# A change to a kernel

A Trainium2 kernel in raw Bass. Each change is traced through the code before it is run; then its result is given, and at the end why.

## The inputs

From the reference program:

~~~python
kernel_name = 'mk_seq_postln_d2_jaxref_r4_7ae0bc'
~~~

The reference program's inputs, by name, type and shape:

~~~text
L0_attn_x: float32 [2, 1024, 512]
L0_attn_cos: float32 [1024, 32]
L0_attn_sin: float32 [1024, 32]
L0_attn_Wq: float32 [512, 512]
L0_attn_Wk: float32 [512, 512]
L0_attn_Wv: float32 [512, 512]
L0_attn_Wo: float32 [512, 512]
L0_ffn_gate_up_packed: int32 [2816, 64]
L0_ffn_gate_up_scales: float16 [4, 2816]
L0_ffn_down_packed: int32 [512, 176]
L0_ffn_down_scales: float16 [11, 512]
L1_attn_Wq: float32 [32, 512]
L1_attn_Wk: float32 [32, 512]
L1_attn_Wog: float32 [512, 512]
L1_attn_Wig: float32 [512, 512]
L1_attn_Wo: float32 [512, 512]
L1_attn_g_norm_w: float32 [512]
L1_ffn_router_weight: float32 [512]
L1_ffn_router_bias: float32 [1]
L1_ffn_w1: float32 [512, 2048]
L1_ffn_b1: float32 [2048]
L1_ffn_w2: float32 [2048, 512]
L1_ffn_b2: float32 [512]
~~~

## The kernel

This version passes the check below. Parts that the changes do not touch are left out, as marked.

~~~python
from contextlib import ExitStack
import concourse.bass as bass
from concourse import mybir
F32 = mybir.dt.float32
F32R = mybir.dt.float32r
F16 = mybir.dt.float16
I32 = mybir.dt.int32
U16 = mybir.dt.uint16
ALU = mybir.AluOpType
ACT = mybir.ActivationFunctionType
AX = mybir.AxisListType
ds = bass.ds
P = 128
NB = 2
T = 1024
C = 512
KC = C // P
BLK = 512
TB = BLK // P
NBLK = NB * T // BLK
HEADS = 16
DH = C // HEADS
# ... lines 23 to 53 left out
class Constants:
    def __init__(self, nc, ctx):
        def sb(name, shape, dt=F32):
            return ctx.enter_context(nc.sbuf_tensor(name, shape, dt))
        self.ident = sb("ident", [P, P])
        self.ones = sb("ones", [P, P])
        self.before = sb("before", [P, P])
        self.head_mask = sb("head_mask", [P, P])
        self.upto = sb("upto", [P, P])
# ... lines 63 to 95 left out
class Carried:
    def __init__(self, nc, ctx):
        self.nc = nc
        size = 202 * 1024 + 64
        self.at = aligned(nc.sbuf_base)
        ctx.enter_context(nc.sbuf_tensor("arena", [P, size // 4], F32))
        self.ps = ctx.enter_context(nc.psum_tensor("ps", [P, 8, 512], F32))
        put = self.put
# ... lines 104 to 117 left out
    def put(self, name, shape, at, dt=F32):
        return self.nc.alloc_sbuf_tensor_at(name, shape, dt, offset=self.at + int(at * 1024))
def linear_attention(nc, x_in, xT, wT, gu_packed, gu_scales, dn_packed, dn_scales, dn_parts, carried, const):
    ctx, sems = ExitStack(), []
    ctx.callback(clear_semaphores, nc, sems)
    with ctx:
        def sb(name, shape, dt=F32):
            return ctx.enter_context(nc.sbuf_tensor(name, shape, dt))
        def sem(name):
            sems.append(nc.alloc_semaphore(name))
            return sems[-1]
        put = carried.put
# ... lines 130 to 170 left out
        ps = carried.ps
        KV, SMALL, PROJ, GROUP, ROWS_T = 0, 1, 4, 4, 0
# ... lines 173 to 188 left out
        s_xtl = sem("a_xt_lo_done")
# ... lines 190 to 227 left out
        s_qh = sem("a_q_hi_done")
        s_ql = sem("a_q_lo_done")
        s_y = sem("a_out_projected")
        s_r = sem("a_residual_added")
# ... lines 232 to 235 left out
        s_ft = sem("a_ffn_xt_transposed")
# ... lines 237 to 249 left out
        def _(sp):
# ... lines 251 to 267 left out
            def rows_of(n, tiles, s):
                first, last = TB * n + tiles[0], TB * n + tiles[-1] + 1
# ... lines 270 to 312 left out
        def _(act):
            def x_high(n):
# ... lines 315 to 317 left out
                cols = slice(2 * P, BLK) if n == 0 else slice(0, BLK)
# ... lines 319 to 433 left out
        def _(dve):
# ... lines 435 to 440 left out
            def x_low(n):
                dve.wait_ge(s_xth, n + 1)
                cols = slice(2 * P, BLK) if n == 0 else slice(0, BLK)
# ... lines 444 to 470 left out
            def kv_blocks(b):
                sums = ps[:, KV, 0:KC * (DH + 1)].rearrange("p (g e) -> p g e", g=KC)
                mask = const.head_mask[:, :].rearrange("p (h e) -> p h e", e=DH)
# ... lines 474 to 641 left out
        def _(pe):
# ... lines 643 to 646 left out
            def tile_kv(b, n, weights=(WK, WV)):
                i = NT * b + n
                h, t = n // TB, n % TB
                bank = PROJ + 2 * (n % 2)
# ... lines 651 to 805 left out
class FinishRows:
    def __init__(self, nc, x, y, junk, const, sb, sem):
        self.x, self.y, self.junk, self.const = x, y, junk, const
# ... lines 809 to 816 left out
        self.s_ye = sem("y_copied")
# ... lines 818 to 820 left out
        self.s_r = sem("fresidual_added")
# ... lines 822 to 848 left out
    def statistics(self, dve, b, t):
        dve.wait_ge(self.s_r, TB * b + t + 1)
# ... lines 851 to 854 left out
    def variance(self, dve, b):
# ... lines 856 to 860 left out
        dve.tensor_scalar(self.var[:, :], self.mv[:, :, 1], LN_EPS, None, ALU.add).then_inc(self.s_var, 1)
    def inverse_std(self, pool, b):
        pool.wait_ge(self.s_var, b + 1)
        pool.tensor_tensor(self.rstd[:, :], self.var[:, :], self.const.minus_half[:, :], ALU.pow).then_inc(self.s_rstd, 1)
# ... lines 865 to 871 left out
    def normalise(self, dve, b, t):
# ... lines 873 to 875 left out
        dve.tensor_scalar(x[:, t, :], x[:, t, :], self.mv[:, t, 0:1], self.rstd[:, t:t + 1], ALU.subtract,
                          ALU.mult).then_inc(self.s_out, 1)
HALF = 64
DK = 32
# ... lines 880 to 885 left out
def feed_forward_to_end(nc, carried, dn_packed, dn_parts, wqkT, wogT, wigT, woT, norm_w, router_w, router_b, x3, score,
# ... lines 887 to 889 left out
    with ctx:
        def sb(name, shape, dt=F32):
            return ctx.enter_context(nc.sbuf_tensor(name, shape, dt))
        def sem(name):
            sems.append(nc.alloc_semaphore(name))
            return sems[-1]
        WQK, WIG, WOG, WO = range(4)
        NW = 4
        REP = P // DK
        w_cols = [P, C, C, C]
        put = carried.put
# ... lines 901 to 906 left out
        acc = [[put(f"acc{part}_{i}", [P, BLK], 160 + 4 * part + 2 * i) for i in range(2)] for part in range(2)]
# ... lines 908 to 920 left out
        o_hi = put("o_hi", [P, KC, BLK], 132, F32R)
        o_lo = put("o_lo", [P, KC, BLK], 140, F32R)
        o_f = put("o_f", [P, KC, BLK], 160)
# ... lines 924 to 935 stand in the diff
        soft = put("soft", [P, TB, REP, DK], 194)
        decay = put("decay", [P, 4, TB, DK], 196)
        qx, qs, kx, ks = (put(name, [P, TB, DK], 198 + i / 2) for i, name in enumerate(("qx", "qs", "kx", "ks")))
        k_pair = put("k_pair", [P, TB, 2, DK], 200)
        q_pair = put("q_pair", [P, TB, 2, DK], 201)
# ... lines 941 to 972 left out
        scores = [put("scores0", [P, T], 152), put("scores1", [P, T], 104)]
# ... lines 974 to 985 left out
        row = [sb(f"row{b}", [P, NT8], I32) for b in range(NB)]
# ... lines 987 to 994 left out
        p_st = put("p_st", [P, 2, 6], 150 + 4 / 8)
        p_mv = [put(f"p_mv{i}", [P, 2, 2], 150 + (5 + i) / 8) for i in range(2)]
        p_var = [put(f"p_var{i}", [P, 2], 150 + (7 + i) / 8) for i in range(2)]
# ... lines 998 to 1004 stand in the diff
        LATE_Y = 1
        s_nw = sem("norm_w_loaded")
# ... lines 1007 to 1013 left out
        s_xtl = sem("bxt_lo_done")
# ... lines 1015 to 1026 left out
        s_sp = sem("softplus_done")
        s_sum = sem("gate_sums_done")
        s_dec = sem("decays_done")
# ... lines 1030 to 1043 stand in the diff
        s_ott = sem("o_transposed")
        s_oh = sem("o_hi_done")
        s_ol = sem("o_lo_done")
        s_of = sem("o_joined")
        s_go = sem("go_done")
        s_sg = sem("gsilu_done")
# ... lines 1050 to 1056 left out
        s_r = sem("gresidual_added")
# ... lines 1058 to 1129 left out
        rows = FinishRows(nc, x, y_sb, f_junk, const, sb, sem)
        block = ctx.enter_context(nc.Block())
        LAST = NBLK - 1
# ... lines 1133 to 1138 left out
            return NBLK if j == FRONT_X else None
        def unit(b, j, part):
            return 2 * (IT * b + j) + part
# ... lines 1142 to 1162 stand in the diff
        routed = score[:, TB:TB + NB * NT8]
        def raw(n):
            w = m_raw[n % SLOTS][:, :, :]
# ... lines 1166 to 1174 left out
        def _(sp):
# ... lines 1176 to 1189 left out
            sp.dma_start(w_raw[WQK][:, :, 0:2 * DK], wqkT).then_inc(s_w[WQK], 16)
            sp.dma_start(w_raw[WQK][:, :, 2 * DK:P], wqkT).then_inc(s_w[WQK], 16)
# ... lines 1192 to 1203 left out
            def chunk(n):
# ... lines 1205 to 1208 left out
                elif n == 2:
                    sp.wait_ge(s_su, TB * NBLK)
# ... lines 1211 to 1249 left out
        def _(act):
            def weight_high(i):
                act.wait_ge(s_w[i], 32 if i == WQK else 16)
                act.activation(w_hi[i][:, :, :], w_raw[i][:, :, :], ACT.Copy).then_inc(s_wh, 1)
            def x_high(k, c):
                act.wait_ge(s_tp, KC * (k - 1) + c + 1)
                act.activation(xt_hi[k % 2][:, c, :], ps[:, x_bank(k, c), :], ACT.Copy).then_inc(s_xth, 1)
# ... lines 1257 to 1262 left out
            def first_group(b, j, part):
# ... lines 1264 to 1269 left out
                act.activation(acc[part][u // 2 % 2][:, :], ps[:, FG, :], ACT.Copy, scale=gu_scale[:, part * IT + j, 0:1]).then_inc(s_g0, 1)
# ... lines 1271 to 1276 left out
            def f_high(k):
                act.wait_ge(s_h, k + 1)
                act.wait_ge(s_dn, max(0, k - HS + 1))
                act.activation(f_hi[k % HS][:, :], f_sg[k % 2][:, :], ACT.Copy).then_inc(s_hh, 1)
            def take_qk(n):
                act.wait_ge(s_qk, n + 1)
                act.wait_ge(s_sum, n)
                act.activation(qk_f[:, :], ps[:, qk_bank(n), :], ACT.Copy).then_inc(s_qkf, 1)
            def take_first_tokens():
                act.wait_ge(s_tok, 1)
                act.activation(first_tokens[:, :, :], ps[:, token_bank(0), :].rearrange("p (t f) -> p t f", t=TB)[:, :, 0:2 * DK],
                               ACT.Copy).then_inc(s_tkc, 1)
            def exponentials(n):
                act.wait_ge(s_qx, n + 1)
                act.activation(kx[:, :, :], tokens(n)[:, :, DK:2 * DK], ACT.Exp, scale=-1.0).then_inc(s_ke, 1)
                act.activation(qx[:, :, :], qx[:, :, :], ACT.Exp).then_inc(s_qe, 1)
            def softplus(n):
                act.wait_ge(s_ks, n + 1)
                act.activation(kx[:, :, :], ks[:, :, :], ACT.Exp).then_inc(s_k2, 1)
                act.wait_ge(s_k2, n + 1)
                act.wait_ge(s_tok, n + 1)
                act.activation(soft[:, :, :, :], kx[:, :, :].unsqueeze(2).to_broadcast([P, TB, REP, DK]), ACT.Ln, bias=1.0).then_inc(s_sp, 1)
            def decays(n):
                act.wait_ge(s_sum, n + 1)
                act.wait_ge(s_s, TB * n)
                act.activation(decay[:, :, :, :].rearrange("p a t d -> p (a t d)"), ps[:, qk_bank(n), :], ACT.Exp, scale=-1.0)
                act.activation(grow[:, :, :].rearrange("p t d -> p (t d)"), ps[:, qk_bank(n), 0:P], ACT.Exp)
                act.activation(dec[:, :], ps[:, token_bank(n), D_COL:D_COL + TB], ACT.Exp, scale=-1.0).then_inc(s_dec, 1)
            def take_pairs(n, t):
# ... lines 1306 to 1309 left out
                if i >= 2:
                    act.wait_ge(s_o, i - 1)
                act.activation(pair_t[t % 2][:, :, :].rearrange("d a n -> d (a n)"), ps[0:2 * DK, feature_bank(n, t), 0:2 * P], ACT.Copy).then_inc(s_pt, 1)
            def take_queries(n, t):
                i = TB * n + t
                act.wait_ge(s_ftt, i + 1)
                if n:
# ... lines 1317 to 1336 stand in the diff
                act.wait_ge(s_pl, KC * n)
                if i == 0:
                    act.wait_ge(rows.s_ss, TB * NBLK)
                if n >= 2:
                    act.wait_ge(s_rms, n - 1)
                act.activation(junk_a[:, :], o_tok[:, :], ACT.Square, accum_out=ss[n % 2][:, t:t + 1]).then_inc(s_ss, 1)
            def o_high(n, t):
# ... lines 1344 to 1347 left out
                act.activation(o_hi[:, :, t * P:(t + 1) * P], ps[:, OT, :].rearrange("p (m n) -> p m n", m=KC), ACT.Copy).then_inc(s_oh, 1)
            def silu(n, m):
# ... lines 1350 to 1354 left out
                elif m == 2:
                    act.wait_ge(s_o, TB * n + TB)
# ... lines 1357 to 1359 left out
                act.activation(sg[m][:, :], ps[:, gate_bank(n, m), :], ACT.Silu).then_inc(s_sg, 1)
            def fold_norm_w(chunks_of_c):
                act.wait_ge(s_nw, 16)
                act.wait_ge(s_w[WO], 16)
                for c in chunks_of_c:
                    act.activation(w_hi[WO][:, c, :], w_raw[WO][:, c, :], ACT.Copy, scale=nw[:, c:c + 1]).then_inc(s_fold, 1)
            def p_high(n, m):
                act.wait_ge(s_p, KC * n + m + 1)
                act.wait_ge(s_y, TB * n)
                act.activation(p_hi[:, m, :], sg[m][:, :], ACT.Copy).then_inc(s_ph, 1)
            def upper_half(n):
# ... lines 1371 to 1384 left out
                act.activation(m_hi[n][:, :, :], raw(n), ACT.Copy).then_inc(m_wh, 1)
# ... lines 1386 to 1389 left out
            def take_scores(b, bank):
                act.wait_ge(s_bc, b + 1)
                act.activation(scores[b][:, :].rearrange("p (a n) -> p a n", a=2), ps[:, bank:bank + 2, :], ACT.Copy).then_inc(s_sb, 1)
            def selected_high(b):
                for c in range(KC):
                    act.wait_ge(m_tp, KC * b + c + 1)
                    act.activation(mxt_hi[:, c, :], ps[:, H + c, :], ACT.Copy).then_inc(m_xth, 1)
            for b in range(NBLK):
                for j in range(IT):
# ... lines 1399 to 1420 left out
                    else:
                        act.activation(late_y[:, :], ps[:, LATE_Y, :], ACT.Copy).then_inc(s_ly, 1)
# ... lines 1423 to 1439 left out
            rows.take(act, LAST, 0, ps[:, FY, :], s_dn)
            for n in range(NBLK):
                for t in range(TB):
# ... lines 1443 to 1445 left out
                    if n == 0 and t == 0:
                        for u in range(1, TB):
                            rows.take(act, LAST, u, ps[:, FY + u, :], s_dn)
# ... lines 1449 to 1454 left out
                    elif n == 0 and t == 1:
                        rows.squares(act, LAST, range(2, TB))
                    elif n == 0 and t == 2:
# ... lines 1458 to 1464 stand in the diff
                        square_o(n, t - 1)
                    if n == 0 and t == 3:
                        take_qk(1)
# ... lines 1468 to 1487 left out
                silu(n, 1)
                if n < LAST:
                    decays(n + 1)
# ... lines 1491 to 1497 stand in the diff
                    take_pairs(n + 1, 0)
                p_high(n, 3)
            upper_half(2)
# ... lines 1501 to 1504 left out
            for b in range(NB):
                if b:
                    selected_high(b)
                for j in range(FT + 1):
                    if j < FT:
# ... lines 1510 to 1516 left out
                        act.activation(h_hi[j % HS][:, :], h[j % 2][:, :], ACT.Copy).then_inc(m_hh, 1)
                    if b == 0 and j == 2:
                        pair_weights(1)
                        take_scores(1, MY + 2)
# ... lines 1521 to 1526 left out
            for t in range(TB - 1):
# ... lines 1528 to 1530 left out
                act.activation(m_shift[:, t:t + 1], m_neg[:, t:t + 1], ACT.Copy, scale=m_rstd[:, t:t + 1]).then_inc(m_sf, 1)
# ... lines 1532 to 1535 left out
        def _(dve):
            def x_low(k, c):
                dve.wait_ge(s_xth, KC * (k - 1) + c + 1)
                dve.tensor_tensor(xt_lo[k % 2][:, c, :], ps[:, x_bank(k, c), :], xt_hi[k % 2][:, c, :].bitcast(F32), ALU.subtract).then_inc(s_xtl, 1)
# ... lines 1540 to 1545 left out
            def late_rows(u):
                r = x[LAST][:, TB - 1, :]
                if u == 12:
                    r = x[LAST][:, TB - 2, :]
                    dve.tensor_scalar(r, r, carried.last_mv[:, 0:1], carried.last_rstd[:, :], ALU.subtract, ALU.mult).then_inc(s_late, 1)
                elif u == 9:
                    dve.wait_ge(s_ly, 1)
                    dve.tensor_tensor(r, late_y[:, :], r, ALU.add).then_inc(s_late, 1)
# ... lines 1554 to 1556 left out
                elif u == 11:
# ... lines 1558 to 1561 left out
                    dve.tensor_scalar(carried.late_var[:, :], carried.late_mv[:, 1:2], LN_EPS, None, ALU.add).then_inc(s_late, 1)
                elif u == 15:
                    dve.wait_ge(s_lrstd, 1)
                    dve.tensor_scalar(r, r, carried.late_mv[:, 0:1], carried.late_rstd[:, :], ALU.subtract, ALU.mult).then_inc(s_late, 1)
# ... lines 1566 to 1570 left out
            def groups(b, j, part):
                u = unit(b, j, part)
                a = acc[part][u // 2 % 2]
                for c in range(1, KC):
# ... lines 1575 to 1579 left out
                    dve.scalar_tensor_tensor(out=a[:, :], in0=ps[:, FG + c, :], scalar=gu_scale[:, part * IT + j, c:c + 1],
                                             in1=a[:, :], op0=ALU.mult, op1=ALU.add).then_inc(s_acc, 1)
            def weight_low(i):
                dve.wait_ge(s_wh, i + 1)
                dve.tensor_tensor(w_lo[i][:, :, :], w_raw[i][:, :, :], w_hi[i][:, :, :].bitcast(F32), ALU.subtract).then_inc(s_wl, 1)
# ... lines 1585 to 1591 left out
            def q_shift(n):
# ... lines 1593 to 1596 left out
                dve.tensor_reduce(q_max[:, :], tokens(n)[:, :, 0:DK], AX.X, ALU.max).then_inc(s_qm, 1)
                dve.wait_ge(s_qm, n + 1)
                dve.tensor_tensor(qx[:, :, :], tokens(n)[:, :, 0:DK], q_max[:, :].unsqueeze(2).to_broadcast([P, TB, DK]),
                                  ALU.subtract).then_inc(s_qx, 1)
            def k_plus_one(n):
                dve.wait_ge(s_ke, n + 1)
                dve.tensor_scalar(kx[:, :, :], kx[:, :, :], 1.0, None, ALU.add).then_inc(s_k1, 1)
            def k_inverse(n):
                dve.wait_ge(s_k1, n + 1)
                dve.reciprocal(ks[:, :, :], kx[:, :, :]).then_inc(s_ks, 1)
# ... lines 1607 to 1609 left out
            def q_normalise(n):
                dve.wait_ge(s_qe, n + 1)
                dve.tensor_reduce(q_sum[:, :], qx[:, :, :], AX.X, ALU.add).then_inc(s_qn, 1)
# ... lines 1613 to 1615 left out
                dve.tensor_tensor(qs[:, :, :], qx[:, :, :], q_inv[:, :].unsqueeze(2).to_broadcast([P, TB, DK]), ALU.mult).then_inc(s_qn, 1)
# ... lines 1617 to 1620 left out
            def copies(v):
                return v.unsqueeze(2).to_broadcast([P, TB, REP, DK])
            def key_pairs(n):
                dve.wait_ge(s_dec, n + 1)
                dve.wait_ge(s_qn, 3 * n + 3)
                dve.wait_ge(s_su, TB * n)
                dve.tensor_tensor(k_pair[:, :, 0, :], ks[:, :, :], grow[:, :, :], ALU.mult)
                dve.tensor_tensor(k_pair[:, :, 1, :], ks[:, :, :], decay[:, 1, :, :], ALU.mult)
            def query_pairs(n):
                for a in range(2):
                    half = slice(a * HALF, (a + 1) * HALF)
                    dve.tensor_tensor(q_pair[half, :, a, :], qs[half, :, :], decay[half, 0, :, :], ALU.mult)
# ... lines 1633 to 1652 stand in the diff
                if i >= 2:
# ... lines 1654 to 1677 stand in the diff
                dve.tensor_tensor(o_lo[:, :, t * P:(t + 1) * P], ps[:, OT, :].rearrange("p (m n) -> p m n", m=KC),
                                  o_hi[:, :, t * P:(t + 1) * P].bitcast(F32), ALU.subtract).then_inc(s_ol, 1)
            def mean_square(n):
                dve.wait_ge(s_ss, TB * n + TB)
                dve.wait_ge(s_rms, n)
                dve.tensor_scalar(ms[:, :], ss[n % 2][:, :], 1.0 / C, GLA_EPS, ALU.mult, ALU.add).then_inc(s_ms, 1)
            def gated(n, m):
                k = KC * n + m
                dve.wait_ge(s_sg, k + 1)
                dve.wait_ge(s_of, TB * n + TB)
                dve.tensor_tensor(sg[m][:, :], sg[m][:, :], o_f[:, m, :], ALU.mult).then_inc(s_p, 1)
            def last_p_low(m):
                dve.wait_ge(s_ph, KC * LAST + m + 1)
                dve.tensor_tensor(p_lo[:, m, :], sg[m][:, :], p_hi[:, m, :].bitcast(F32), ALU.subtract).then_inc(s_pll, 1)
            def residual(n, t):
# ... lines 1693 to 1696 left out
                dve.scalar_tensor_tensor(out=x[n][:, t, :], in0=ps[:, y_bank(n, t), :], scalar=rms[n % 2][:, t:t + 1], in1=x[n][:, t, :],
                                         op0=ALU.mult, op1=ALU.add).then_inc(s_r, 1)
                dve.wait_ge(s_r, i + 1)
                dve.memset(filler[:, :], 0.0)
                dve.bn_stats(st[:, t, :], x[n][:, t, :]).then_inc(s_st, 1)
            def variance(n):
# ... lines 1703 to 1707 left out
                dve.tensor_scalar(var[:, :], mv[:, :, 1], LN_EPS, None, ALU.add).then_inc(s_var, 1)
            def normalise(n):
                dve.wait_ge(s_rstd, n + 1)
                for t in range(TB):
                    dve.tensor_scalar(x[n][:, t, :], x[n][:, t, :], mv[:, t, 0:1], rstd[:, t:t + 1], ALU.subtract,
                                      ALU.mult).then_inc(s_out, 1)
            def router(n):
                dve.wait_ge(s_out, TB * n + TB)
                dve.wait_ge(s_sc, n)
                if n == 0:
                    dve.wait_ge(s_rw, 32)
                    dve.wait_ge(rows.s_r, TB * NBLK)
                elif n == 2:
                    dve.wait_ge(s_cnt, 3 * NT8 - 1)
                for t in range(TB):
                    dve.wait_ge(s_dot, TB * n + t)
                    dve.tensor_tensor_reduce(out=router_junk[:, :], in0=x[n][:, t, :], in1=rw_sb[:, :], scale=1.0, scalar=0.0,
                                             op0=ALU.mult, op1=ALU.add, accum_out=dot[:, t:t + 1]).then_inc(s_dot, 1)
                dve.wait_ge(s_dot, TB * n + TB)
                dve.tensor_scalar(score[:, TB + TB * n:TB + TB * (n + 1)], dot[:, :], rb_sb[:, 0:1], None, ALU.add).then_inc(s_sc, 1)
            def lower_half(n):
                dve.wait_ge(m_wh, n + 1)
                dve.tensor_tensor(m_lo[n][:, :, :], raw(n), m_hi[n][:, :, :].bitcast(F32), ALU.subtract).then_inc(m_wl, 1)
            def diagonals(b):
# ... lines 1732 to 1738 left out
                dve.tensor_tensor(diag[b][:, :, :], const.ident[:, :].unsqueeze(1).to_broadcast([P, NT8, P]),
                                  routed[:, tiles].unsqueeze(2).to_broadcast([P, NT8, P]), ALU.mult).then_inc(s_diag, 1)
# ... lines 1741 to 1785 left out
            def selected_residual(b):
# ... lines 1787 to 1789 left out
                for t in range(TB):
                    dve.wait_ge(m_b2, 2 * TB * b + t + 1)
                    dve.scalar_tensor_tensor(out=xsel[b][:, t, :], in0=b2_sb[:, :], scalar=sel[b][:, t, 1:2], in1=xsel[b][:, t, :],
                                             op0=ALU.mult, op1=ALU.add).then_inc(m_b2, 1)
            def add_outputs(b):
                for t in range(TB):
                    dve.wait_ge(m_yt, TB * b + t + 1)
                    dve.wait_ge(m_b2, 2 * TB * b + TB + t + 1)
                    dve.scalar_tensor_tensor(out=xsel[b][:, t, :], in0=ps[:, MY + t, :], scalar=sel[b][:, t, 1:2], in1=xsel[b][:, t, :],
                                             op0=ALU.mult, op1=ALU.add).then_inc(m_r, 1)
# ... lines 1800 to 1802 left out
            def finish_selected(t):
# ... lines 1804 to 1806 left out
                dve.scalar_tensor_tensor(out=x_, in0=ps[:, MY + t, :], scalar=sel[1][:, t, 1:2], in1=x_, op0=ALU.mult, op1=ALU.add).then_inc(m_r, 1)
# ... lines 1808 to 1815 left out
                dve.tensor_scalar(m_var[:, t:t + 1], m_mv[:, t, 1:2], LN_EPS, None, ALU.add).then_inc(m_vr, 1)
                if t < TB - 1:
                    dve.tensor_scalar(m_neg[:, t:t + 1], m_mv[:, t, 0:1], -1.0, None, ALU.mult).then_inc(m_ng, 1)
            def normalise_selected(t):
                x_ = xsel[1][:, t, :]
                dve.wait_ge(m_rs, t + 2)
                dve.tensor_scalar(x_, x_, m_mv[:, t, 0:1], m_rstd[:, t:t + 1], ALU.subtract, ALU.mult).then_inc(m_out, 1)
            dve.memset(counts[:, 1, :], 0.0).then_inc(s_czero, 1)
            for b in range(NBLK):
                for j in range(IT):
# ... lines 1826 to 1847 left out
                    elif b < LAST:
                        if j == ROWS - 1:
                            rows.mean_square(dve, b - 1)
                        elif ROWS <= j < IT - 1:
                            rows.step(dve, b - 1, 2 * (j - ROWS) + 1)
                    elif j >= ROWS_LAST:
                        rows.step(dve, b - 1, 2 * (j - ROWS_LAST) + 1)
# ... lines 1855 to 1862 left out
                    elif b == LAST and j == FRONT_SUMS + 1:
                        key_copies(0)
                        rows.mean_square(dve, b - 1)
            weight_low(WIG)
            for c in range(KC):
# ... lines 1868 to 1879 stand in the diff
                    if n == 0 and t == 3:
                        weight_low(WOG)
                    if n == 1:
                        rows.add_residual(dve, LAST, t)
# ... lines 1884 to 1887 left out
                    if n == 0 and t == 1:
                        rows.mean_square(dve, LAST)
                    if n == LAST:
                        rank(0, 2 + t)
                if n == 1:
                    rows.variance(dve, LAST)
# ... lines 1894 to 1959 left out
            for b in range(NB):
                first, behind = ((0, PLAIN_0), (PLAIN_0, NPL))[b]
# ... lines 1962 to 1979 left out
        def _(pool):
# ... lines 1981 to 2109 left out
            for b in range(NB):
                for j in range(FT):
# ... lines 2112 to 2115 left out
                    pool.tensor_tensor(h_lo[j % HS][:, :], h[j % 2][:, :], h_hi[j % HS][:, :].bitcast(F32), ALU.subtract).then_inc(m_hl, 1)
# ... lines 2117 to 2125 left out
        def _(pe):
# ... lines 2127 to 2131 left out
            def project(b, j, part):
# ... lines 2133 to 2135 left out
                for c in range(KC):
                    if xn is not None:
                        pe.wait_ge(s_xtl, KC * (xn - 1) + c + 1)
# ... lines 2139 to 2147 left out
                    pe.matmul(ps[:, FG + c, :], gu_val[:, o, c, :], xt_hi[b % 2][:, c, :], start=True, stop=False)
                    pe.matmul(ps[:, FG + c, :], gu_val[:, o, c, :], xt_lo[b % 2][:, c, :], start=False, stop=True).then_inc(s_gu, 1)
            def down_tiles(k, tiles):
# ... lines 2151 to 2157 left out
                for t in tiles:
                    if k == 0 and t == LATE_Y:
                        pe.wait_ge(s_ly, 1)
                    if j == 0 and b:
                        pe.wait_ge(rows.s_ye, TB * (b - 1) + t + 1)
# ... lines 2163 to 2165 left out
                    ins.then_inc(s_dn, 1)
            def transpose_x(k, c):
                if k == NBLK + 1:
# ... lines 2169 to 2185 stand in the diff
                    bank_left(unit(LAST, FRONT_QK, 1), 0)
                for c in range(KC):
                    ins = three_products(pe, ps[:, qk_bank(n), :], w_hi[WQK][:, c, :], w_lo[WQK][:, c, :], xt_hi[n % 2][:, c, :], xt_lo[n % 2][:, c, :],
                                         c == 0, c == KC - 1)
# ... lines 2190 to 2196 stand in the diff
                    ins = pe.transpose(ps[:, token_bank(n), t * P:(t + 1) * P], qk_f[:, t * P:(t + 1) * P], const.ident[:, :])
                ins.then_inc(s_tok, 1)
            def gate_sums(n):
# ... lines 2200 to 2203 left out
                for a, m in enumerate((const.within, const.to_half, const.upto, const.before)):
                    pe.matmul(ps[:, qk_bank(n), a * P:(a + 1) * P], m[:, :], soft[:, :, 0, :], start=True, stop=True)
                for t in range(TB):
                    ins = pe.matmul(ps[:, token_bank(n), D_COL + t:D_COL + t + 1], soft[:, t, :, :].rearrange("p r d -> p (r d)"),
                                    const.ones[:, 0:1], start=True, stop=True)
                ins.then_inc(s_sum, 1)
            def transpose_features(n, t):
# ... lines 2211 to 2217 stand in the diff
                elif i == 1:
                    pe.wait_ge(rows.s_ye, TB * NBLK)
                F = feature_bank(n, t)
                pe.transpose(ps[0:2 * DK, F, 0:P], k_pair[:, t, :, :].rearrange("p a d -> p (a d)"), const.ident[:, :])
                pe.transpose(ps[0:2 * DK, F, P:2 * P], q_pair[:, t, :, :].rearrange("p a d -> p (a d)"), const.ident[:, :])
                pe.transpose(ps[:, F, 2 * P:3 * P], q_state[:, t, :, :].rearrange("p r d -> p (r d)"), const.ident[:, :]).then_inc(s_ftt, 1)
# ... lines 2224 to 2250 stand in the diff
                pe.wait_ge(s_ot, i + 1)
                pe.wait_ge(s_ol, i)
                for m in range(KC):
                    ins = pe.transpose(ps[:, OT, m * P:(m + 1) * P], o_tok[:, m * P:(m + 1) * P], const.ident[:, :])
                ins.then_inc(s_ott, 1)
            def gate_x(n, m, chunks_of_c=range(KC)):
                k = KC * n + m
                if n == 0:
                    if m == 0:
                        pe.wait_ge(s_wl, 2)
                    if m < 3:
# ... lines 2262 to 2275 stand in the diff
            def gate_o(n, m):
                if m == 0:
                    pe.wait_ge(s_ol, TB * n + TB)
# ... lines 2279 to 2295 left out
                if c == KC - 1:
                    ins.then_inc(s_y, 1)
            def out_bank_left(n, t):
# ... lines 2299 to 2307 stand in the diff
            def selected_transposes(b):
                pe.wait_ge(s_sel, 16 * TB * (b + 1))
                if b == 0:
                    pe.wait_ge(s_ol, TB * NBLK)
                    pe.wait_ge(s_ot, TB * NBLK)
                    pe.wait_ge(s_s, TB * NBLK)
                for c in range(KC):
                    if b:
                        pe.wait_ge(m_g, FT * b - KC + c + 1)
                    for t in range(TB):
                        ins = pe.transpose(ps[:, H + c, t * P:(t + 1) * P], xsel[b][:, t, c * P:(c + 1) * P], const.ident[:, :])
# ... lines 2319 to 2331 left out
            def down(b, j):
# ... lines 2333 to 2337 left out
                if b == 0 and j == 0:
                    pe.wait_ge(s_sb, NB)
                    pe.wait_ge(s_r, TB * NBLK)
# ... lines 2341 to 2356 left out
                if j == FT - 1:
                    ins.then_inc(m_yt, 1)
            def broadcast_scores(b, bank):
# ... lines 2360 to 2366 stand in the diff
                    ins = pe.matmul(ps[:, bank + a, :], const.ones[:, :], diag[b][:, 4 * a:4 * a + 4, :].rearrange("p a n -> p (a n)"),
                                    start=True, stop=True)
                ins.then_inc(s_bc, 1)
# ... lines 2370 to 2395 left out
            for c in range(KC):
                transpose_x(NBLK + 1, c)
            down_tiles(IT * NBLK - 1, range(TB))
# ... lines 2399 to 2408 stand in the diff
                        gate_x(0, t)
                    else:
                        project_qk(1)
# ... lines 2412 to 2430 left out
                if n < LAST:
                    gate_sums(n + 1)
                if n:
# ... lines 2434 to 2440 stand in the diff
            for t in range(2):
                out_bank_left(LAST, t)
                project_chunks(LAST, t, range(KC - 1))
# ... lines 2444 to 2450 left out
            broadcast_scores(1, MY + 2)
# ... lines 2452 to 2472 left out
def transformer_two_layers(nc, x, xT, wqT, wkT, wvT, woT, gu_packed, gu_scales, dn_packed, dn_scales,
# ... lines 2474 to 2481 left out
    with ExitStack() as ctx:
        const = Constants(nc, ctx)
        score = ctx.enter_context(nc.sbuf_tensor("score", [P, TB + NB * NT8], F32))
        carried = Carried(nc, ctx)
        linear_attention(nc, tiles(x), contracted(xT), [contracted(w) for w in (wkT, wvT, wqT, woT)],
                         gu_packed.rearrange("(k w) o -> w k o", w=P // NIB), gu_scales, dn_packed, dn_scales, dn_parts, carried, const)
# ... lines 2488 to 2528 left out
~~~

## The check

Each version is built for the chip and then run in the instruction-level simulator with its race detector on. The run must end, and the outputs must be finite and agree with the reference within bounds. A version can fail by a data race, a semaphore race, a deadlock, NaN or inf, wrong values, a read of memory that it has not written, or a refusal by the build. The simulator fills memory that was never written with NaN and refuses most reads of bytes that still belong to an earlier tile.

## Change 1, to the kernel above

~~~diff
--- before.py
+++ after.py
@@ -924,12 +924,11 @@
         p_hi = put("p_hi", [P, KC, BLK], 168, F32R)
         p_lo = put("p_lo", [P, KC, BLK], 176, F32R)
         q_state = put("q_state", [P, TB, REP, DK], 72)
-        k_end = put("k_end", [P, TB, REP, DK], 74)
+        k_end = put("k_end", [P, TB, DK], 74)
         pair_t = [put(f"pair_t{i}", [2 * DK, 2, P], 84 + i) for i in range(2)]
-        q_parts = [put(f"q_parts{i}", [P, P], 102 + i / 2, F32R) for i in range(2)]
+        q_rows = [put(f"q_rows{i}", [P, P], 102 + i / 2) for i in range(2)]
         at = [put(f"gat{i}", [P, P], 103 + i / 2) for i in range(2)]
-        state = [put(f"state{i}", [P, C], 104 + 2 * i) for i in range(2)]
-        s_parts = [put(f"s_parts{i}", [P, C], 148 + 2 * i, F32R) for i in range(2)]
+        state = [put(f"state{i}", [P, P], 104 + i / 2) for i in range(2)]
         o_tok = put("o_tok", [P, C], 184)
         qk_f = put("qk_f", [P, BLK], 194)
         first_tokens = put("first_tokens", [P, TB, 2 * DK], 192)
@@ -998,7 +997,7 @@
         p_rstd = [put(f"p_rstd{i}", [P, 2], 150 + (9 + i) / 8) for i in range(2)]
         m_filler = sb("mfiller", [P, 1])
         ps = carried.ps
-        G, Y, F, A, O, S, OT = 0, 2, 3, 4, 5, 6, 7
+        Y, F, TOK, AS, BC, OT = 1, 3, 4, 5, 6, 7
         D_COL = 128
         MY, H = 0, 4
         FY, FG = 0, 4
@@ -1030,14 +1029,11 @@
         s_ft = sem("features_ready")
         s_ftt = sem("features_transposed")
         s_pt = sem("pairs_taken")
-        s_qh = sem("q_parts_hi_done")
-        s_ql = sem("q_parts_lo_done")
+        s_qt = sem("queries_taken")
         s_a = sem("scores_done")
         s_at = sem("scores_masked")
         s_su = sem("state_update_done")
         s_s = sem("state_ready")
-        s_sh = sem("state_hi_done")
-        s_sl = sem("state_lo_done")
         s_o = sem("o_done")
         s_ot = sem("o_taken")
         s_ss = sem("o_squares_summed")
@@ -1142,21 +1138,21 @@
         def qk_bank(n):
             return F if n else FG
         def token_bank(n):
-            return A if n else FG + 1
+            return TOK if n else FG + 1
         def tokens(n):
             if n == 0:
                 return first_tokens[:, :, :]
             return ps[:, token_bank(n), :].rearrange("p (t f) -> p t f", t=TB)[:, :, 0:2 * DK]
         def gate_bank(n, m):
-            return {2: Y, 3: S}.get(m, G + m) if n == 0 else G + m % 2
+            return (0, 1, 2, AS)[m] if n == 0 else (1, 0, 1, 2)[m]
+        def out_at(n, j):
+            return (4 + 2 * (j % 2), slice((j // 2) * P, (j // 2 + 1) * P)) if n == 0 else (2 * j, slice(0, P))
         def feature_bank(n, t):
             return OT if n == 0 and t == 0 else F
         def y_bank(n, t):
-            return (Y, F if n == LAST else G + 1)[t % 2]
+            return F if n == LAST and t % 2 else Y
         def x_bank(k, c):
-            if k <= NBLK + 1:
-                return FG + c
-            return G
+            return FG + c if k <= NBLK + 1 else F
         NPL = NB * NT8 // 2
         NPB = NPL // NB
         PLAIN_0 = 2
@@ -1317,20 +1313,18 @@
                     act.wait_ge(s_pl, KC * n - 1)
                 if i >= 2:
                     act.wait_ge(s_o, i - 1)
-                act.activation(q_parts[t % 2][:, :], ps[:, feature_bank(n, t), 2 * P:3 * P], ACT.Copy).then_inc(s_qh, 1)
-            def state_high(n, t):
-                i = TB * n + t
-                act.wait_ge(s_s, i + 1)
-                if i:
-                    act.wait_ge(s_o, i)
-                act.activation(s_parts[t % 2][:, :], state[t % 2][:, :], ACT.Copy).then_inc(s_sh, 1)
+                act.activation(q_rows[t % 2][:, :], ps[:, feature_bank(n, t), 2 * P:3 * P], ACT.Copy).then_inc(s_qt, 1)
             def take_o(n, t):
                 i = TB * n + t
                 act.wait_ge(s_o, i + 1)
                 act.wait_ge(s_ott, i)
                 act.wait_ge(s_ss, i)
                 act.wait_ge(s_pl, KC * n)
-                act.activation(o_tok[:, :], ps[:, O, :], ACT.Copy).then_inc(s_ot, 1)
+                if n == 0:
+                    chunks_out, chunks_in = "p (h a c) -> p a h c", ps[:, 4:8:2, 0:2 * P].rearrange("p a (h c) -> p a h c", c=P)
+                    act.activation(o_tok[:, :].rearrange(chunks_out, a=2, c=P), chunks_in, ACT.Copy).then_inc(s_ot, 1)
+                else:
+                    act.activation(o_tok[:, :].rearrange("p (j c) -> p j c", c=P), ps[:, 0:8:2, 0:P], ACT.Copy).then_inc(s_ot, 1)
             def square_o(n, t):
                 i = TB * n + t
                 act.wait_ge(s_ot, i + 1)
@@ -1458,7 +1452,6 @@
                         weight_high(WOG)
                     elif n == 0 and t == 3:
                         fold_norm_w(range(2))
-                    state_high(n, t)
                     if n == 0 and t == 0:
                         rows.squares(act, LAST, range(2))
                     if t:
@@ -1491,7 +1484,7 @@
                 p_high(n, 1)
                 silu(n, 2)
                 if n == 2:
-                    take_scores(0, O)
+                    take_scores(0, BC)
                 p_high(n, 2)
                 silu(n, 3)
                 if n < LAST:
@@ -1633,20 +1626,12 @@
             def query_copies(n):
                 dve.tensor_tensor(q_state[:, :, :, :], copies(qs[:, :, :]), copies(decay[:, 2, :, :]), ALU.mult)
             def key_copies(n):
-                dve.tensor_tensor(k_end[:, :, :, :], copies(ks[:, :, :]), copies(decay[:, 3, :, :]), ALU.mult).then_inc(s_ft, 1)
+                dve.tensor_tensor(k_end[:, :, :], ks[:, :, :], decay[:, 3, :, :], ALU.mult).then_inc(s_ft, 1)
             def features(n):
                 key_pairs(n)
                 query_pairs(n)
                 query_copies(n)
                 key_copies(n)
-            def q_low(n, t):
-                i = TB * n + t
-                dve.wait_ge(s_qh, i + 1)
-                q = q_parts[t % 2]
-                for a in (1, 3):
-                    part = slice(a * DK, (a + 1) * DK)
-                    ins = dve.tensor_tensor(q[part, :], ps[part, feature_bank(n, t), 2 * P:3 * P], q[part, :].bitcast(F32), ALU.subtract)
-                ins.then_inc(s_ql, 1)
             def mask(n, t):
                 i = TB * n + t
                 dve.wait_ge(s_a, i + 1)
@@ -1654,24 +1639,18 @@
                     dve.wait_ge(s_o, i - 1)
                 if n:
                     dve.wait_ge(s_pl, KC * n - 1)
-                dve.tensor_tensor(at[t % 2][:, :], ps[:, A, 0:P], const.upto[:, :], ALU.mult).then_inc(s_at, 1)
+                dve.tensor_tensor(at[t % 2][:, :], ps[:, AS, P:2 * P], const.upto[:, :], ALU.mult).then_inc(s_at, 1)
             def next_state(n, t):
                 i = TB * n + t
                 dve.wait_ge(s_su, i + 1)
-                if i >= 2:
-                    dve.wait_ge(s_sl, i - 1)
+                dve.wait_ge(s_a, i + 1)
+                dve.wait_ge(s_o, i)
                 if n % 2 == 0 and t == 0:
-                    dve.tensor_copy(state[t % 2][:, :], ps[:, S, :]).then_inc(s_s, 1)
+                    dve.tensor_copy(state[t % 2][:, :], ps[:, AS, 0:P]).then_inc(s_s, 1)
                 else:
                     dve.wait_ge(s_s, i)
                     dve.scalar_tensor_tensor(out=state[t % 2][:, :], in0=state[1 - t % 2][:, :], scalar=dec[:, t:t + 1],
-                                             in1=ps[:, S, :], op0=ALU.mult, op1=ALU.add).then_inc(s_s, 1)
-            def state_low(n, t):
-                i = TB * n + t
-                dve.wait_ge(s_sh, i + 1)
-                low = slice(P // 2, P)
-                dve.tensor_tensor(s_parts[t % 2][low, :], state[t % 2][low, :], s_parts[t % 2][low, :].bitcast(F32),
-                                  ALU.subtract).then_inc(s_sl, 1)
+                                             in1=ps[:, AS, 0:P], op0=ALU.mult, op1=ALU.add).then_inc(s_s, 1)
             def o_low(n, t):
                 i = TB * n + t
                 dve.wait_ge(s_oh, i + 1)
@@ -1868,12 +1847,10 @@
                 x_low(NBLK + 1, c)
             for n in range(NBLK):
                 for t in range(TB):
-                    q_low(n, t)
+                    mask(n, t)
                     next_state(n, t)
-                    mask(n, t)
                     if 0 < n < LAST:
                         x_low(NBLK + n + 1, t)
-                    state_low(n, t)
                     if n == 0 and t == 0:
                         for i in range(2 * (IT - ROWS_LAST), 3 * TB + 1):
                             rows.step(dve, LAST - 1, i)
@@ -2169,17 +2146,17 @@
                     bank_left(unit(NBLK, 0, 0), c)
                     pe.wait_ge(rows.s_out, TB * 2)
                 elif k > NBLK:
-                    if c:
-                        pe.wait_ge(s_xtl, KC * (k - 1) + c)
-                    else:
-                        pe.wait_ge(s_sg, KC * (k - NBLK - 1) - 1)
+                    i = TB * (k - NBLK - 1) + c
+                    pe.wait_ge(s_pt, i + 1)
+                    pe.wait_ge(s_qt, i + 1)
+                    if c == 0:
                         pe.wait_ge(rows.s_out, TB * (k - NBLK + 1))
                 for t in range(TB):
                     ins = pe.transpose(ps[:, x_bank(k, c), t * P:(t + 1) * P], x[k % NBLK][:, t, c * P:(c + 1) * P], const.ident[:, :])
                 ins.then_inc(s_tp, 1)
             def project_qk(n):
                 pe.wait_ge(s_xtl, KC * (NBLK + n))
-                pe.wait_ge(s_ql, TB * n)
+                pe.wait_ge(s_qt, TB * n)
                 pe.wait_ge(s_pt, TB * n)
                 if n == 0:
                     pe.wait_ge(s_wl, 1)
@@ -2190,7 +2167,7 @@
                 ins.then_inc(s_qk, 1)
             def transpose_qk(n):
                 pe.wait_ge(s_qkf, n + 1)
-                pe.wait_ge(s_at, TB * n)
+                pe.wait_ge(s_ot, TB * n)
                 if n == 0:
                     bank_left(unit(LAST, FRONT_TOK, 1), 1)
                 for t in range(TB):
@@ -2211,7 +2188,9 @@
                 i = TB * n + t
                 pe.wait_ge(s_ft, n + 1)
                 pe.wait_ge(s_pt, i)
-                pe.wait_ge(s_ql, i)
+                pe.wait_ge(s_qt, i)
+                if 0 < n < LAST:
+                    pe.wait_ge(s_xtl, KC * (NBLK + n) + t)
                 if i == 0:
                     pe.wait_ge(s_acc, 3 * unit(NBLK, 0, 0))
                     pe.wait_ge(s_xtl, KC * (NBLK + 1))
@@ -2224,27 +2203,40 @@
             def update(n, t):
                 i = TB * n + t
                 pe.wait_ge(s_s, i)
+                pe.wait_ge(s_at, i)
                 if n == 1 and t == 0:
                     pe.wait_ge(s_sg, KC)
                 if n == LAST and t == 0:
                     pe.wait_ge(s_sb, 1)
-                pe.matmul(ps[:, S, :], k_end[:, t, :, :].rearrange("p r d -> p (r d)"), x[n][:, t, :], start=True, stop=True).then_inc(s_su, 1)
+                for j in range(KC):
+                    ins = pe.matmul(ps[j * DK:(j + 1) * DK, AS, 0:P], k_end[:, t, :], x[n][:, t, j * P:(j + 1) * P],
+                                    start=True, stop=True, skip_group_check=True)
+                ins.then_inc(s_su, 1)
             def scores(n, t):
                 i = TB * n + t
                 pe.wait_ge(s_pt, i + 1)
                 pe.wait_ge(s_at, i)
                 pe.wait_ge(s_dec, n + 1)
-                pe.matmul(ps[:, A, 0:P], pair_t[t % 2][:, 0, :], pair_t[t % 2][:, 1, :], start=True, stop=True).then_inc(s_a, 1)
+                pe.matmul(ps[:, AS, P:2 * P], pair_t[t % 2][:, 0, :], pair_t[t % 2][:, 1, :], start=True, stop=True).then_inc(s_a, 1)
             def outputs(n, t):
                 i = TB * n + t
                 first = n % 2 == 0 and t == 0
                 pe.wait_ge(s_at, i + 1)
                 pe.wait_ge(s_ot, i)
-                ins = pe.matmul(ps[:, O, :], at[t % 2][:, :], x[n][:, t, :], start=True, stop=first)
                 if not first:
-                    pe.wait_ge(s_ql, i + 1)
-                    pe.wait_ge(s_sl, i)
-                    ins = pe.matmul(ps[:, O, :], q_parts[t % 2][:, :], s_parts[1 - t % 2][:, :], start=False, stop=True)
+                    pe.wait_ge(s_qt, i + 1)
+                    pe.wait_ge(s_s, i)
+                if n and t == 0:
+                    pe.wait_ge(s_sg, KC * n)
+                for chunks_of_o in ((0, 1), (2, 3)) if n == 0 else (range(KC),):
+                    for j in chunks_of_o:
+                        bank, cols = out_at(n, j)
+                        ins = pe.matmul(ps[:, bank, cols], at[t % 2][:, :], x[n][:, t, j * P:(j + 1) * P], start=True, stop=first)
+                    if not first:
+                        for j in chunks_of_o:
+                            bank, cols = out_at(n, j)
+                            d = slice(j * DK, (j + 1) * DK)
+                            ins = pe.matmul(ps[:, bank, cols], q_rows[t % 2][d, :], state[1 - t % 2][d, :], start=False, stop=True)
                 ins.then_inc(s_o, 1)
             def transpose_o(n, t):
                 i = TB * n + t
@@ -2262,14 +2254,13 @@
                         pe.wait_ge(rows.s_ye, TB * LAST + m + 1)
                     else:
                         pe.wait_ge(s_s, TB)
-                elif m >= 2:
+                        pe.wait_ge(s_at, TB)
+                elif m == 0:
+                    pe.wait_ge(s_r, TB * n)
+                elif m == 2:
                     pe.wait_ge(s_sg, k - 1)
-                elif m == 1:
-                    pe.wait_ge(s_r, TB * n)
-                elif n < LAST:
-                    pe.wait_ge(s_xtl, KC * (NBLK + n + 1))
                 else:
-                    pe.wait_ge(s_sg, k - 1)
+                    pe.wait_ge(s_ot, TB * n + TB)
                 for c in chunks_of_c:
                     three_products(pe, ps[:, gate_bank(n, m), :], w_hi[WIG][:, c, m * P:(m + 1) * P], w_lo[WIG][:, c, m * P:(m + 1) * P],
                                    xt_hi[n % 2][:, c, :], xt_lo[n % 2][:, c, :], c == 0, False)
@@ -2299,9 +2290,9 @@
                 i = TB * n + t
                 if n == 0 and t == 0:
                     pe.wait_ge(s_wl, 4)
-                pe.wait_ge(s_r, max(i - 1, TB * n))
+                pe.wait_ge(s_r, max(i - 1, TB * n) if n == LAST else i)
                 if t == 0:
-                    pe.wait_ge(s_ot, TB * n + TB)
+                    pe.wait_ge(s_sg, KC * n + 3)
             def project_out(n, t):
                 out_bank_left(n, t)
                 project_chunks(n, t, range(KC))
@@ -2360,7 +2351,7 @@
                 pe.wait_ge(s_diag, b + 1)
                 if b == 0:
                     pe.wait_ge(s_ot, TB * LAST)
-                    pe.wait_ge(s_s, TB * LAST)
+                    pe.wait_ge(s_ol, TB * LAST)
                 else:
                     pe.wait_ge(s_r, TB * NBLK)
                 for a in range(2):
@@ -2399,10 +2390,10 @@
             for n in range(NBLK):
                 for t in range(TB):
                     transpose_features(n, t)
+                    update(n, t)
+                    scores(n, t)
                     if 0 < n < LAST:
                         transpose_x(NBLK + n + 1, t)
-                    update(n, t)
-                    scores(n, t)
                     if n:
                         project_out(n - 1, t)
                     elif t < 3:
@@ -2434,7 +2425,7 @@
                     gate_x(n, 2)
                 gate_o(n, 2)
                 if n == 2:
-                    broadcast_scores(0, O)
+                    broadcast_scores(0, BC)
                 if n:
                     gate_x(n, 3)
                 gate_o(n, 3)
~~~

### Trace

1. The diff, in order.
   - SBUF: `k_end` shrinks to [P,TB,DK]. `q_parts` becomes fp32 `q_rows`. `state` becomes [P,P] at 104 and 104.5. `s_parts` goes.
   - Banks: Y=1, F=3, TOK=4, AS=5, BC=6, OT=7.
   - Semaphores: `s_qt` replaces `s_qh`/`s_ql`; `s_sh`/`s_sl` go.
   - Bank maps: `gate_bank`, `out_at`, `y_bank`, `x_bank`, `token_bank`.
   - ACT: `take_queries`, strided `take_o`, no `state_high`.
   - DVE: no `q_low`/`state_low`; `mask` precedes `next_state`, which gains waits on `s_a` and `s_o`.
   - PE: new waits in `transpose_x`, `project_qk`, `transpose_qk`, `transpose_features`, `gate_x`, `out_bank_left`, `broadcast_scores`; four-way `update` and `outputs`; `transpose_x` moved behind `scores`.

2. Space. `k_end` holds 4·32·4 = 512 B at 74, behind `q_state` at 72 to 74. `q_rows` takes 102 to 103, `at` 103 to 104, `state` 104 to 105, all inside ranges held before. `scores1` at 104 is filled by `take_scores(1, …)`, which waits for `s_bc` 2. `broadcast_scores(1)` waits for `s_r` 16, after every state read.

3. Is the arithmetic the same?
   - `update` puts k_endᵀ·x chunk j on partitions 32j to 32j+31, so `state[32j+d, c]` is feature d against column 128j+c.
   - `dec` comes from `soft` over (r d), replicated four times, so each row has its own decay.
   - Transposed `q_state` has the same (r d) rows. `q_rows[d, :]` against `state[d, :]` gives 128 tokens by chunk j.
   - Both operands are fp32 and start on the same partition.
   - Starts 0/32/64/96 are the positions the Trainium skill's TensorE page names for row and column tiles.

4. Written bits in `outputs`.
   - n ≥ 1: chunk j has bank 2j alone; a full matmul with start, then a 32-row one without. They add correctly.
   - n = 0: j = 0, 1, 2, 3 map to (4, cols 0), (6, cols 0), (4, cols 128), (6, cols 128). Chunks 0 and 1 finish before the start of chunk 2 clears bank 4. Clearing touches bits, not data.
   - Row tiles 0 and 2 in bank 4 are separated by full-height matmuls. For n ≥ 1 neighbouring row tiles hit different banks.
   - In AS, the start of `scores` clears the bits of the update columns, but nothing accumulates there. The four `update` matmuls are column tiles in four quadrants.

5. `take_o` layout. For n = 0, out column is 256h+128a+c and input is bank 4+2a, column 128h+c, so j = 2h+a agrees with `out_at`. For n ≥ 1, `0:8:2` gives banks 0,2,4,6, 128 columns each, 512 in all.

6. Does AS collide? `update(i)` waits `s_s` i and `s_at` i, so both DVE reads of trip i-1 are done. `mask` waits `s_a` i+1, and matmuls complete in program order, so `update(i)` has landed too. `next_state` repeats `s_a` i+1. At i=0 all counts are 0 or 1; at i=5, `update` needs 5/5; at i=15, 15/15. `gate_x(0,3)` uses AS behind `s_s` 4 and the added `s_at` 4, and `update(1,0)` waits `s_sg` 4. At n=0, `decays(0)` reads bank 5 before `s_ft` can rise.

7. State reuse. `next_state(i)` writes `state[t%2]`, last read by `outputs(i-1)`, and waits `s_o` i. `outputs(i)` reads `state[1-t%2]` behind `s_s` i. At i=8 the copy overwrites `state[0]`, read by `outputs(7)`; `s_o` 8 covers it. `q_rows` has `s_o` i-1, two buffers deep. `outputs(8)` is first and reads neither.

8. Could the new wait loop? `next_state(i)` needs `outputs(i-1)`, which needs `s_at` i, `s_s` i-1 and `s_ot` i-1, all older. With `mask` first on DVE, `outputs(i)` needs no `next_state(i)`. No cycle in the printed lines.

9. Bank F now carries features, x transposes and qk.
   - `transpose_x(5+n, t)` waits `s_pt` and `s_qt` i+1.
   - The next `transpose_features(n, t)` waits `s_xtl` 4(4+n)+t. For n=1, t=1 that is 21, exactly after x_low(6,0): 4·5+1. Middle: n=2, t=2 is 26.
   - `project_qk(2)` waits 24, all four of k=6. `project_qk(1)` waits 20, `s_qt` 4, `s_pt` 4.
   - Dropped `s_sg` 4n-1: it guarded bank 0. The overwrite of `xt_hi[(n+1)%2]` is still behind `s_tp`, and PE matmuls finish in order after `gate_x(n-1,3)`.

10. Does the move deadlock ACT? `x_high` needs `transpose_x(t)`, now needing `take_queries(t)`. If ACT ran `x_high` before `take_queries` it would stick at n=1. The deciding ACT lines (1443 to 1454) are left out; nothing printed shows that order. The end-of-block `take_pairs(n+1,0)` needs `transpose_features(n+1,0)`, whose waits are older, including `s_xtl` 20 and 24.

11. Bank 4. `transpose_qk(n)` waits `s_ot` 4n, so outputs of n-1 are taken. `outputs(n,0)` overwrites the tokens after `s_at`, behind `scores`' `s_dec` n+1; that is behind `s_sum`, the softplus and `exponentials`, which waits `s_qx`. Its call site is left out.

12. Banks 0, 1, 2.
   - Bank 1: `project_out(n,0)` waits `s_sg` 4n+3, covering gates m=0 and 2. Later t wait `s_r` i, one bank deep. `gate_x(n,0)` waits `s_r` 4n; m=2 waits `s_sg` 4n+1.
   - Banks 0 and 2: m=1 and 3 wait `s_ot` 4n+4, and `outputs(n,0)` waits `s_sg` 4n.
   - n=LAST: odd t uses F with `s_r` max(i-1, 12); t=1 gives 12. F's features were taken behind `s_qt` 16 and `scores`' `s_pt` 16.

13. Banks 6 and 7 for `broadcast_scores(0, BC)`: `s_ot` 12 frees 6, `s_ol` 12 frees 7 (o_low follows o_high). `update(3,0)` waits `s_sb` 1 before PE reaches bank 6 or 7 again. `selected_transposes(0)` waits `s_ol`, `s_ot`, `s_s` 16.

14. `transpose_o(0,0)` writes OT, which `take_queries(0,0)` reads. `take_o(0,0)` raises `s_ot`; if it follows `take_queries` on ACT's FIFO queue the read is over. `transpose_features(0,1)` also waits `s_qt` 1. The call site is left out.

15. Does strided `take_o` meet others? Its pattern names even banks; meanwhile PE may write 1, AS 5 or F 3 (at n=0 also 2, where `take_o` reads 4 and 6) and DVE reads 1, 3, 5 or 7. These are different banks, so no collision by the skill's bank × quadrant rule.

16. Weighing. No fault follows from printed lines. The residual risk is a hang in the unseen ACT order (step 10) or around `transpose_qk`. The riskiest new access is `next_state` and `mask` sharing bank AS with `update`; `pe.wait_ge(s_at, i)` with `pe.wait_ge(s_s, i)` closes it. The forecast is that the version passes.

Verdict before the run: it passes the check (chance of passing: 80 in 100).

### Result

The version failed with a data race.

~~~text
PsumBankConflict: PSUM bank conflict (core 0): PE WRITE(ps) and the earlier PE WRITE(ps) both use PSUM bank 4, partitions 0-31, and nothing orders them: the earlier instruction is PE instruction #2600 and engine PE is only synchronized with PE instructions through #2581. PSUM collision: two Tensor Engine matmuls from different row tiles (stationary operands at SBUF partitions 0 and 64, tiling mode 32x128) write the same PSUM bank quadrant (partitions 0-127 and 0-127) without ordering. The PE array runs different row tiles of one tiling mode concurrently; on trn2 this is NRT error 1004 (PSUM_COLLISION) at 4 or more fp32 columns per matmul and silently wrong sums at 1-2 columns.
Prior Instruction I-9217 :  PE Matmult out=[dt.float32@ps_set+2048:[[4096, 128], [1, 128]]] in=[dt.float32@state0_2944_set:[[128, 32], [1, 128]], dt.float32@q_rows1_2941_set:[[128, 32], [1, 128]]] start_tensor_calc=False stop_tensor_calc=True tile_size=(32, 128) tile_position=(0, 0) 
Current Instruction I-9221 :  PE Matmult out=[dt.float32@ps_set+2176:[[4096, 128], [1, 128]]] in=[dt.float32@state0_2944_set+8192:[[128, 32], [1, 128]], dt.float32@q_rows1_2941_set+8192:[[128, 32], [1, 128]]] start_tensor_calc=False stop_tensor_calc=True tile_size=(32, 128) tile_position=(64, 0) 
~~~

## Trying a fix

The two matmuls named are I-9217, PE reading `state0` and `q_rows1` from partition 0, and I-9221, reading them from partition 64. The offsets `ps_set+2048` and `+2176` are bank 4, columns 0 and 128: chunks 0 and 2 of `outputs(0, 1)` under the new `out_at`. Step 4 saw the pair but took the full-height matmuls between them for an order. Queue order is none between row tiles, and PE is synchronized only through #2581. Chunks 1 and 3 repeat the slip in bank 6, from partitions 32 and 96. For n >= 1 each row tile has its own bank. At n = 0 banks 0, 1, 2 and AS belong to the gates, and F and OT are in use too, so spreading the chunks is no cure. A completion count between the pairs is needed: raised by chunk 1, awaited before chunk 2.

~~~diff
--- before.py
+++ after.py
@@ -1031,4 +1031,5 @@
         s_pt = sem("pairs_taken")
         s_qt = sem("queries_taken")
+        s_first_pair = sem("first_row_tiles_done")
         s_a = sem("scores_done")
         s_at = sem("scores_masked")
@@ -2237,5 +2238,9 @@
                             bank, cols = out_at(n, j)
                             d = slice(j * DK, (j + 1) * DK)
+                            if n == 0 and j == 2:
+                                pe.wait_ge(s_first_pair, t)
                             ins = pe.matmul(ps[:, bank, cols], q_rows[t % 2][d, :], state[1 - t % 2][d, :], start=False, stop=True)
+                            if n == 0 and j == 1:
+                                ins.then_inc(s_first_pair, 1)
                 ins.then_inc(s_o, 1)
             def transpose_o(n, t):
~~~

At n = 0 the count rises for t = 1, 2, 3 and is awaited at 1, 2, 3, always behind its own increment in the PE queue, so it cannot deadlock. Matmuls complete in order, so chunk 1 covers chunk 0 as well; chunk 3 follows the same wait. Later trips are ordered by `s_ot`. One semaphore is added where the change freed three. The remaining risk is a second fault after this early stop, in the strided `take_o` or the left-out ACT order. Chance of passing: 77 in 100.

The patched version passed the check.

The run confirms that a PE completion count between the two pairs of state products removes the conflict, and that the strided `take_o` and the left-out ACT order hid no second failure; the patched version was not run on a chip. The patch cures the fault. It keeps the new banks and the four-way split, and in block 0 it only holds the state products of chunks 2 and 3 until those of chunks 0 and 1 are complete. For n >= 1 the printed banks need no such wait.

## Why change 1 failed

The deciding rule is in the message and on the Trainium skill's PSUM page: different row tiles may not write one bank × quadrant at the same time, and software has to order them. Before the change one product over all 128 rows of `q_parts` and `s_parts` wrote bank O, so there was one row tile and nothing to order.

The page measured such writes as error 1004 at four or more columns. Here full-height matmuls stand between the tiles, and this sequence was not run on silicon, so whether it does harm on a chip is unsettled.

The trace in hindsight. Step 4 reached the exact pair and closed it wrongly: "Row tiles 0 and 2 in bank 4 are separated by full-height matmuls." It assumed that instructions between two matmuls on the PE queue order them. The printed loop has no `wait_ge` between chunk 0's and chunk 2's state products.

In-order start and end of matmuls does not exclude overlap: the skill's TensorE page describes row tiles starting about 4 ns apart. Step 4's other finding, separate banks for n ≥ 1, holds, and the patched version leaves those trips as they were.

Step 16's "No fault follows from printed lines" was false, since the printed `out_at` and `outputs` show this fault. Step 16 also ranked bank AS as the riskiest place, which was the wrong one.

To carry over. When a full-height matmul is split into row tiles, list bank and quadrant for each tile position. Any two different row tiles of one tiling mode that share one need a wait or an explicit drain that puts the later behind the completion of the earlier; other matmuls between them on the PE queue do not count as that order.
